# A change to a kernel

A Trainium2 kernel in raw Bass. Each change is traced through the code before it is run; then its result is given, and at the end why.

## The inputs

The reference program's inputs, by name, type and shape:

~~~text
L0_attn_x: float32 [4, 1024, 256]
L0_attn_Wq: float32 [2048, 256]
L0_attn_Wk: float32 [512, 256]
L0_attn_Wv: float32 [512, 256]
L0_attn_Wo: float32 [256, 2048]
L0_ffn_gate_w: float32 [256, 64]
L0_ffn_bias: float32 [64]
L0_ffn_w_gate: float32 [64, 256, 96]
L0_ffn_w_up: float32 [64, 256, 96]
L0_ffn_w_down: float32 [64, 96, 256]
L0_ffn_ws_gate: float32 [256, 96]
L0_ffn_ws_up: float32 [256, 96]
L0_ffn_ws_down: float32 [96, 256]
~~~

## The kernel

This version passes the check below. Parts that the changes do not touch are left out, as marked.

~~~python
from contextlib import ExitStack
import numpy as np
import concourse.bass as bass
from concourse import mybir
F32 = mybir.dt.float32
F32R = mybir.dt.float32r
BF16 = mybir.dt.bfloat16
I32 = mybir.dt.int32
ALU = mybir.AluOpType
ACT = mybir.ActivationFunctionType
AX = mybir.AxisListType
P = 128
B, SEQ, HID = 4, 1024, 256
HEADS, KV_HEADS, HD = 16, 4, 128
GROUP = HEADS // KV_HEADS
NT = SEQ // P
NC = HID // P
EPS = 1e-5
NEG = -1e30
WA = NC * 4 * HD
WB = NC * 2 * HD
WO = GROUP * HID
WPACK = WA + WB + WO
MACROS_PER_GROUP = NT // 2
GROUPS = B * KV_HEADS
MACROS = GROUPS * MACROS_PER_GROUP
ROWS = MACROS * 2 * GROUP
PARTS = 2 * MACROS
ROW_STEPS = ROWS + 6
BATCH_STEPS = ROWS // B
PSLOTS = NT + 1
def big_tile(m):
    return NT - 1 - m
def row_tile(r):
    m = (r // 8) % MACROS_PER_GROUP
    return big_tile(m) if r % 8 < GROUP else m
def row_chunks(r):
    blocks = row_tile(r) + 1
    return [(first, min(4, blocks - first)) for first in range(0, blocks, 4)]
CHUNKS_BEFORE = [0]
for _r in range(ROWS):
    CHUNKS_BEFORE.append(CHUNKS_BEFORE[-1] + len(row_chunks(_r)))
def part_blocks(p):
    return row_tile(4 * p) + 1
def part_slot(p):
    return 0 if p % 2 == 0 else part_blocks(p - 1)
def before_transposes(s):
    m8, e = divmod(s, 8)
    if s >= 0 and e == 1 and m8 >= 1:
        return [("av", 2 * m8 - 1, 2)]
    if s >= 0 and e == 2 and m8 + 1 < MACROS:
        return [("q", m8 + 1, 0)]
    return []
def after_transposes(s):
# ... lines 55 to 71 left out
    if e == 6 and g + 1 < GROUPS:
        out.append(("k" if m < 2 else "v", g + 1, m % 2))
    return out
def units_at(s):
    return before_transposes(s) + after_transposes(s)
FIRST_UNITS = [("xt", 0, u) for u in range(4)] + [("k", 0, 0), ("k", 0, 1), ("q", 0, 0), ("q", 0, 1), ("v", 0, 0), ("v", 0, 1)]
def misc_uses():
    order = list(FIRST_UNITS)
    for s in range(ROW_STEPS):
        order += [u for u in units_at(s) if u[0] != "av"]
    return order
MISC_ORDER = misc_uses()
MISC_AT = {u: n for n, u in enumerate(MISC_ORDER)}
ROPE_AT = {u: n for n, u in enumerate([u for u in MISC_ORDER if u[0] in "qk"])}
V_AT = {u: n for n, u in enumerate([u for u in MISC_ORDER if u[0] == "v"])}
Y_NORM, X1_NORM, X_NORM = 6, 23, 44
STAT_STAGES = 9
def attention(nc, consts, x, wpack, x1_rows, rows, sums):
    with ExitStack() as ctx:
        def sb(name, shape, dt=F32):
            return ctx.enter_context(nc.sbuf_tensor(name, shape, dt))
        def sem(name):
            return ctx.enter_context(nc.semaphore(name))
        ident = sb("ident", [P, P])
        ident_bf = sb("ident_bf", [P, P], BF16)
        mask_bf = sb("mask_bf", [P, P], BF16)
        cosT = sb("cosT", [P, NT, P])
        sinT = sb("sinT", [P, NT, P])
        xT = sb("xT", [P, 2, 2, NC, NT, P], F32R)
        raw_kv = sb("raw_kv", [P, NC, 2 * HD])
        raw_q = sb("raw_q", [P, 2, NC, 2 * HD])
        raw_o = sb("raw_o", [P, GROUP, HID])
        w_kv = sb("w_kv", [P, 2, NC, 2 * HD], F32R)
        w_q = sb("w_q", [P, 2, 2, NC, 2 * HD], F32R)
        w_o = sb("w_o", [P, 2, GROUP, HID], F32R)
        q = sb("q", [P, 2, 2, GROUP, 2, P], F32R)
        kT = sb("kT", [P, 2, 2, SEQ], F32R)
        v = sb("v", [P, 2, 2, NT, HD], F32R)
        probs = sb("probs", [P, 3, SEQ])
        pT = sb("pT", [P, 2, PSLOTS, GROUP, P], F32R)
        avT = sb("avT", [P, 2, GROUP, P], F32R)
        y = sb("y", [P, NT, HID])
        xw = sb("xw", [P, NT, HID])
        xb = sb("xb", [P, NT, HID])
        rope_c = sb("rope_c", [P, 2, 512])
        rope_s = sb("rope_s", [P, 2, 512])
        neg_max = sb("neg_max", [P, 16])
        row_sum = sb("row_sum", [P, 16])
        inv_sum = sb("inv_sum", [P, 16])
        stats, mv = sb("stats", [P, NT, 6]), sb("mv", [P, NT, 2])
        var, rstd, newton = sb("var", [P, NT]), sb("rstd", [P, NT]), sb("newton", [P, NT])
        s_ps = ctx.enter_context(nc.psum_tensor("s_ps", [P, 2, SEQ], F32))
        t_ps = [ctx.enter_context(nc.psum_tensor(f"t_ps{i}", [P, 512], F32)) for i in range(2)]
        av_ps = ctx.enter_context(nc.psum_tensor("av_ps", [P, 512], F32))
        misc_ps = ctx.enter_context(nc.psum_tensor("misc_ps", [P, 512], F32))
        ident_in, tables_in, masks_in = sem("ident_in"), sem("tables_in"), sem("masks_in")
        table_ready, table_read = sem("table_ready"), sem("table_read")
        zeroed, zeros_out = sem("zeroed"), sem("zeros_out")
        kv_in, q_in, o_in = sem("kv_in"), sem("q_in"), sem("o_in")
        kv_hi, kv_lo, wq_hi, wq_lo, o_hi, o_lo = (sem(n) for n in ("kv_hi", "kv_lo", "wq_hi", "wq_lo", "o_hi", "o_lo"))
        xt_ready, xt_hi, xt_lo = sem("xt_ready"), sem("xt_hi"), sem("xt_lo")
        qk_ready, cos_done, swap_done, sin_done, rope_done = (sem(n) for n in ("qk_ready", "cos_done", "swap_done", "sin_done", "rope_done"))
        qk_hi, qk_lo = sem("qk_hi"), sem("qk_lo")
        v_ready, v_hi, v_lo = sem("v_ready"), sem("v_hi"), sem("v_lo")
        scores_ready, max_ready, exp_done = sem("scores_ready"), sem("max_ready"), sem("exp_done")
        inv_ready, y_chain = sem("inv_ready"), sem("y_chain")
        t_ready, t_hi, t_lo = sem("t_ready"), sem("t_hi"), sem("t_lo")
        av_ready, av_hi, av_lo = sem("av_ready"), sem("av_hi"), sem("av_lo")
        out_ready, y_done = sem("out_ready"), sem("y_done")
        chain, settle, rstd_ready, applied = sem("norm_chain"), sem("stats_settled"), sem("rstd_ready"), sem("applied")
        xw_in, xb_in, x1_done, x1_out, x2_out = (sem(n) for n in ("xw_in", "xb_in", "x1_done", "x1_out", "x2_out"))
        block = ctx.enter_context(nc.Block())
        def tiles(a):
            return a.rearrange("(t p) n -> p t n", p=P)
        def pair(a, m):
            return a[:, m:NT - m:NT - 1 - 2 * m]
        def norms_before(kind, b):
            order = [("x", 0)]
            for n in range(B):
                order += ([("x", n + 1)] if n + 1 < B else []) + [("y", n), ("x1", n)]
            return order.index((kind, b))
        def norm_at(s):
            b, at = divmod(s, BATCH_STEPS)
            for first, kind, of in ((Y_NORM, "y", b - 1), (X1_NORM, "x1", b - 1), (X_NORM, "x", b + 1)):
                if 0 <= of < B and first <= at < first + STAT_STAGES + 8:
                    return kind, of, at - first
            return None
        @block.sync
        def _(sp):
# ... lines 161 to 178 left out
            def finished(b):
                sp.wait_ge(x1_done, 4 * (b + 1))
                sp.dma_start(x1_rows[b], xb[:]).then_inc(x1_out, 16)
                sp.wait_ge(applied, 8 * (norms_before("x1", b) + 1))
                sp.dma_start(tiles(rows[b * SEQ:(b + 1) * SEQ, 0:HID]), xw[:]).then_inc(x2_out, 16)
# ... lines 184 to 187 left out
            for group in range(1, GROUPS):
                weights(group)
                b = group // KV_HEADS
                if group % KV_HEADS == 2:
                    if b >= 1:
# ... lines 193 to 195 left out
                        sp.wait_ge(x2_out, 16 * b)
                    else:
                        sp.wait_ge(xt_ready, 4)
                    if b + 1 < B:
                        sp.dma_start(xw[:], tiles(x[b + 1])).then_inc(xw_in, 16)
            finished(B - 1)
            sp.wait_ge(x1_out, 16 * B)
            sp.wait_ge(x2_out, 16 * B)
        @block.tensor
        def _(pe):
            def begin_misc(unit):
                if not MISC_AT[unit]:
                    pe.wait_ge(table_read, 4)
                    return
                kind, of, n = MISC_ORDER[MISC_AT[unit] - 1]
                if kind == "xt":
                    pe.wait_ge(xt_lo, 4 * of + n + 1)
                elif kind in "qk":
                    pe.wait_ge(swap_done, ROPE_AT[kind, of, n] + 1)
                elif kind == "v":
                    pe.wait_ge(v_lo, V_AT[kind, of, n] + 1)
                else:
                    pe.wait_ge(y_done, 2 * of + n + 1)
            def transpose_x(b, u):
                c, half = u % NC, u // NC
                pe.wait_ge(applied, 8 * norms_before("x", b) + 4 * half + 4)
                begin_misc(("xt", b, u))
                for i in range(4):
                    last = pe.transpose(misc_ps[:, i * P:(i + 1) * P], xw[:, 4 * half + i, c * P:(c + 1) * P], ident[:])
                last.then_inc(xt_ready, 1)
            PASSES = [(c, a, s) for c in range(NC) for a, s in ((0, 0), (0, 1), (1, 0))]
            def project_q(macro, half):
                g, m = divmod(macro, MACROS_PER_GROUP)
                b = g // KV_HEADS
                begin_misc(("q", macro, half))
                pe.wait_ge(xt_lo, 4 * (b + 1))
                pe.wait_ge(wq_lo, g + 1)
                for h in range(2):
                    for n, (c, a, s) in enumerate(PASSES):
                        last = pe.matmul(misc_ps[:, h * 256:(h + 1) * 256], w_q[:, s, half, c, h * HD:(h + 1) * HD],
                                         pair(xT[:, b % 2, a, c], m), start=(n == 0), stop=(n == len(PASSES) - 1))
                last.then_inc(qk_ready, 1)
            def project_k(g, u):
                b = g // KV_HEADS
                begin_misc(("k", g, u))
                pe.wait_ge(xt_lo, 4 * (b + 1))
                pe.wait_ge(kv_lo, g + 1)
                for n, (c, a, s) in enumerate(PASSES):
                    last = pe.matmul(misc_ps[:], w_kv[:, s, c, 0:HD], xT[:, b % 2, a, c, 4 * u:4 * u + 4],
                                     start=(n == 0), stop=(n == len(PASSES) - 1))
                last.then_inc(qk_ready, 1)
            def project_v(g, u):
                b = g // KV_HEADS
                begin_misc(("v", g, u))
                pe.wait_ge(xt_lo, 4 * (b + 1))
                pe.wait_ge(kv_lo, g + 1)
                for t in range(4):
                    for n, (c, a, s) in enumerate(PASSES):
                        last = pe.matmul(misc_ps[:, t * HD:(t + 1) * HD], xT[:, b % 2, a, c, 4 * u + t], w_kv[:, s, c, HD:2 * HD],
                                         start=(n == 0), stop=(n == len(PASSES) - 1))
                last.then_inc(v_ready, 1)
            def scores(r):
                macro, e = divmod(r, 8)
                g, h, big = macro // MACROS_PER_GROUP, e % 4, e < 4
                if r >= 2:
                    pe.wait_ge(exp_done, r - 1)
                if big and h % 2 == 0:
                    pe.wait_ge(qk_lo, ROPE_AT["q", macro, h // 2] + 1)
                if macro % MACROS_PER_GROUP == 0 and e == 0:
                    pe.wait_ge(qk_lo, ROPE_AT["k", g, 1] + 1)
                width = (row_tile(r) + 1) * P
                for lo in range(0, width, 512):
                    hi = min(width, lo + 512)
                    out = s_ps[:, r % 2, lo:hi]
                    for n, (a, s) in enumerate(((0, 0), (0, 1), (1, 0))):
                        if n == 2 and hi == width:
                            pe.matmul(s_ps[:, r % 2, width - P:width], ident_bf[:], mask_bf[:], start=False, stop=False)
                        last = pe.matmul(out, q[:, macro % 2, a, h, int(big)], kT[:, g % 2, s, lo:hi], start=(n == 0), stop=(n == 2))
                last.then_inc(scores_ready, 1)
            def transpose_probs(r):
                pe.wait_ge(exp_done, r + 1)
                for u, (first, count) in enumerate(row_chunks(r)):
                    n = CHUNKS_BEFORE[r] + u
                    if n >= 2:
                        pe.wait_ge(t_lo, n - 1)
                    for j in range(count):
                        last = pe.transpose(t_ps[n % 2][:, j * P:(j + 1) * P], probs[:, r % 3, (first + j) * P:(first + j + 1) * P], ident[:])
                    last.then_inc(t_ready, 1)
# ... lines 284 to 299 left out
            def output(p, half):
                g = p // 8
                begin_misc(("out", p, half))
                pe.wait_ge(av_lo, p + 1)
                pe.wait_ge(o_lo, g + 1)
                for h in range(2):
                    for n, (a, s) in enumerate(((0, 0), (0, 1), (1, 0))):
                        last = pe.matmul(misc_ps[:, h * HID:(h + 1) * HID], avT[:, a, 2 * half + h], w_o[:, s, 2 * half + h],
                                         start=(n == 0), stop=(n == 2))
                last.then_inc(out_ready, 1)
            def unit(kind, of, n):
                if kind == "xt":
                    transpose_x(of, n)
                elif kind == "q":
                    project_q(of, n)
                elif kind == "k":
                    project_k(of, n)
                elif kind == "v":
                    project_v(of, n)
                elif kind == "av":
                    attend(of, n)
                else:
                    output(of, n)
            pe.wait_ge(ident_in, 16)
            pe.wait_ge(tables_in, 32)
            for n in range(4):
                if n >= 1:
                    pe.wait_ge(table_read, n)
                for i in range(4):
                    t = 4 * (n % 2) + i
                    last = pe.transpose(misc_ps[:, i * P:(i + 1) * P], probs[:, n // 2, t * P:(t + 1) * P], ident[:])
                last.then_inc(table_ready, 1)
            for u in FIRST_UNITS:
# ... lines 333 to 344 left out
        def _(dve):
            link = Links(dve, chain, 0, 0)
            def norm_stage(kind, b, i):
                src = xb if kind == "x1" else xw
                if i == 0:
                    if kind == "x":
                        dve.wait_ge(xw_in, 16 * (b + 1))
                    elif kind == "y":
                        dve.wait_ge(y_done, 2 * PARTS // B * (b + 1))
                    else:
                        dve.wait_ge(x1_done, 4 * (b + 1))
                if i < 4:
                    for t in (2 * i, 2 * i + 1):
                        last = dve.bn_stats(stats[:, t], src[:, t])
                    if i == 3:
                        link(last)
                        dve.sem_inc(settle, 1)
                elif i == 4:
                    if norms_before(kind, b):
                        dve.wait_ge(applied, 8 * norms_before(kind, b))
                    for t in range(NT):
                        last = dve.bn_aggr(mv[:, t], stats[:, t])
                    link(last)
                elif i == 5:
                    link(dve.tensor_scalar(var[:], mv[:, :, 1], EPS, None, ALU.add))
                    link(dve.tensor_scalar(rstd[:].bitcast(I32), var[:].bitcast(I32), 1, None, ALU.arith_shift_right))
                    link(dve.tensor_scalar(rstd[:].bitcast(I32), rstd[:].bitcast(I32), -1.0, float(0x5F3759DF), ALU.mult, ALU.add))
                elif i < 9:
                    newton_step(dve, link, var, rstd, newton)
                    if i == 8:
                        newton_step(dve, link, var, rstd, newton)
                        dve.sem_inc(rstd_ready, 1)
            def x_low(b, u):
                c, half = u % NC, u // NC
                dve.wait_ge(xt_hi, 4 * b + u + 1)
                hi, lo = (xT[:, b % 2, s, c, 4 * half:4 * half + 4] for s in range(2))
                dve.tensor_tensor(lo, misc_ps[:].rearrange("p (t n) -> p t n", n=P), hi.bitcast(F32), ALU.subtract).then_inc(xt_lo, 1)
            def rope_cos(kind, of, half):
                n = ROPE_AT[kind, of, half]
                dve.wait_ge(qk_ready, n + 1)
                if n >= 2:
                    dve.wait_ge(qk_lo, n - 1)
                if kind == "q":
                    table = pair(cosT, of % MACROS_PER_GROUP).unsqueeze(1).broadcast_to([P, 2, 2, P])
                    shape = lambda a: a.rearrange("p (h t n) -> p h t n", h=2, t=2)
                else:
                    table = cosT[:, 4 * half:4 * half + 4]
                    shape = lambda a: a.rearrange("p (t n) -> p t n", n=P)
                dve.tensor_tensor(shape(rope_c[:, n % 2]), shape(misc_ps[:]), table, ALU.mult).then_inc(cos_done, 1)
            def v_low(g, u):
                n = V_AT["v", g, u]
                dve.wait_ge(v_hi, n + 1)
                hi, lo = (v[:, g % 2, s, 4 * u:4 * u + 4] for s in range(2))
                dve.tensor_tensor(lo, misc_ps[:].rearrange("p (t n) -> p t n", n=HD), hi.bitcast(F32), ALU.subtract).then_inc(v_lo, 1)
            def row_max(r):
                dve.wait_ge(scores_ready, r + 1)
                dve.reduce_max(neg_max[:, r % 16:r % 16 + 1], s_ps[:, r % 2, 0:(row_tile(r) + 1) * P], AX.X, negate=True).then_inc(max_ready, 1)
            def inverse(p):
                at = slice(4 * p % 16, 4 * p % 16 + 4)
                dve.wait_ge(exp_done, 4 * p + 4)
                dve.reciprocal(inv_sum[:, at], row_sum[:, at]).then_inc(inv_ready, 1)
            def probs_low(r):
                slot = part_slot(r // 4)
                for u, (first, count) in enumerate(row_chunks(r)):
                    n = CHUNKS_BEFORE[r] + u
                    dve.wait_ge(t_hi, n + 1)
                    hi, lo = (pT[:, s, slot + first:slot + first + count, r % 4] for s in range(2))
                    dve.tensor_tensor(lo, t_ps[n % 2][:, 0:count * P].rearrange("p (j n) -> p j n", n=P),
                                      hi.bitcast(F32), ALU.subtract).then_inc(t_lo, 1)
            def attended_low(p):
                dve.wait_ge(av_hi, p + 1)
                dve.tensor_tensor(avT[:, 1], av_ps[:].rearrange("p (h n) -> p h n", n=P), avT[:, 0].bitcast(F32), ALU.subtract).then_inc(av_lo, 1)
            def add_output(p, half):
                g, t = p // 8, row_tile(4 * p)
                dve.wait_ge(out_ready, 2 * p + half + 1)
                dve.wait_ge(inv_ready, p + 1)
                if p == 0:
                    dve.wait_ge(zeros_out, 16 * (B + 3))
                if half:
                    dve.wait_ge(y_done, 2 * p + 1)
                elif g % KV_HEADS:
                    dve.wait_ge(y_done, 2 * p - 14)
                if g % KV_HEADS == KV_HEADS - 1 and p % 8 == 0 and half:
                    if g + 1 < GROUPS:
                        dve.wait_ge(xt_ready, 4 * (g // KV_HEADS + 2))
                    else:
                        dve.wait_ge(x2_out, 16 * (B - 1))
                for h in range(2):
                    src = misc_ps[:, h * HID:(h + 1) * HID]
                    inv = inv_sum[:, (4 * p + 2 * half + h) % 16:(4 * p + 2 * half + h) % 16 + 1]
                    target = xw if g % KV_HEADS == KV_HEADS - 1 and half and h else y
                    if h:
                        dve.wait_ge(y_chain, 2 * p + half + 1)
                    if g % KV_HEADS == 0 and half == 0 and h == 0:
                        last = dve.tensor_scalar(y[:, t], src, inv, None, ALU.mult)
                    else:
                        last = dve.scalar_tensor_tensor(target[:, t], src, inv, y[:, t], ALU.mult, ALU.add)
                    last.then_inc(y_done if h else y_chain, 1)
            def unit(kind, of, n):
                if kind == "xt":
                    x_low(of, n)
                elif kind in "qk":
                    rope_cos(kind, of, n)
                elif kind == "v":
                    v_low(of, n)
                elif kind == "av":
                    if n:
                        inverse(of)
                        attended_low(of)
                else:
                    add_output(of, n)
            for n in range(2):
                dve.wait_ge(table_ready, n + 1)
                dve.tensor_copy(cosT[:, 4 * n:4 * n + 4], misc_ps[:].rearrange("p (t n) -> p t n", n=P)).then_inc(table_read, 1)
            for i in range(STAT_STAGES):
                norm_stage("x", 0, i)
            for u in FIRST_UNITS:
                unit(*u)
            for s in range(-1, ROW_STEPS):
                if s + 1 < ROWS:
                    row_max(s + 1)
                if 1 <= s <= ROWS:
# ... lines 467 to 473 left out
                norm = norm_at(s)
                if norm and norm[2] < STAT_STAGES:
                    norm_stage(*norm)
        @block.scalar
        def _(act):
            def x_high(b, u):
                c, half = u % NC, u // NC
                act.wait_ge(xt_ready, 4 * b + u + 1)
                if b >= 2:
                    act.wait_ge(qk_ready, ROPE_AT["q", 16 * (b - 1) - 1, 1] + 1)
                    act.wait_ge(v_ready, 8 * (b - 1))
                act.activation(xT[:, b % 2, 0, c, 4 * half:4 * half + 4], misc_ps[:].rearrange("p (t n) -> p t n", n=P), ACT.Copy).then_inc(xt_hi, 1)
            def rope_swap(kind, of, half):
                n = ROPE_AT[kind, of, half]
                act.wait_ge(cos_done, n + 1)
                act.activation(rope_s[0:64, n % 2], misc_ps[64:128], ACT.Copy)
                act.activation(rope_s[64:128, n % 2], misc_ps[0:64], ACT.Copy).then_inc(swap_done, 1)
            def rope_high(kind, of, half):
                n = ROPE_AT[kind, of, half]
                act.wait_ge(rope_done, n + 1)
                if kind == "q":
                    if of >= 2:
                        act.wait_ge(scores_ready, 8 * (of - 1))
                    hi = q[:, of % 2, 0, 2 * half:2 * half + 2]
                    act.activation(hi, rope_c[:, n % 2].rearrange("p (h t n) -> p h t n", h=2, t=2), ACT.Copy).then_inc(qk_hi, 1)
                else:
                    if of >= 2:
                        act.wait_ge(scores_ready, 32 * (of - 1))
                    act.activation(kT[:, of % 2, 0, 512 * half:512 * half + 512], rope_c[:, n % 2], ACT.Copy).then_inc(qk_hi, 1)
            def v_high(g, u):
                act.wait_ge(v_ready, V_AT["v", g, u] + 1)
                if g >= 2:
                    act.wait_ge(av_ready, 8 * (g - 1))
                act.activation(v[:, g % 2, 0, 4 * u:4 * u + 4], misc_ps[:].rearrange("p (t n) -> p t n", n=HD), ACT.Copy).then_inc(v_hi, 1)
            def exponentials(r):
                width = (row_tile(r) + 1) * P
                act.wait_ge(max_ready, r + 1)
                if r >= 3:
                    act.wait_ge(t_ready, CHUNKS_BEFORE[r - 2])
                else:
                    act.wait_ge(table_ready, 4)
                act.activation(probs[:, r % 3, 0:width], s_ps[:, r % 2, 0:width], ACT.Exp, bias=neg_max[:, r % 16:r % 16 + 1],
                               accum_out=row_sum[:, r % 16:r % 16 + 1]).then_inc(exp_done, 1)
            def probs_high(r):
                p = r // 4
                slot = part_slot(p)
                if r % 4 == 0 and p - p % 2 > 0:
                    act.wait_ge(av_ready, p - p % 2)
                for u, (first, count) in enumerate(row_chunks(r)):
                    n = CHUNKS_BEFORE[r] + u
                    act.wait_ge(t_ready, n + 1)
                    act.activation(pT[:, 0, slot + first:slot + first + count, r % 4],
                                   t_ps[n % 2][:, 0:count * P].rearrange("p (j n) -> p j n", n=P), ACT.Copy).then_inc(t_hi, 1)
            def attended_high(p):
                act.wait_ge(av_ready, p + 1)
                if p:
                    act.wait_ge(out_ready, 2 * p)
                act.activation(avT[:, 0], av_ps[:].rearrange("p (h n) -> p h n", n=P), ACT.Copy).then_inc(av_hi, 1)
            def split_kv(g):
                act.wait_ge(kv_in, 16 * (g + 1))
                if g:
                    act.wait_ge(v_ready, 2 * g)
                act.activation(w_kv[:, 0], raw_kv[:], ACT.Copy).then_inc(kv_hi, 1)
            def split_q(g):
                act.wait_ge(q_in, 32 * (g + 1))
                if g:
                    act.wait_ge(qk_ready, ROPE_AT["q", 4 * g - 1, 1] + 1)
                act.activation(w_q[:, 0], raw_q[:], ACT.Copy).then_inc(wq_hi, 1)
            def split_o(g):
                act.wait_ge(o_in, 16 * (g + 1))
                if g:
                    act.wait_ge(out_ready, 16 * g)
                act.activation(w_o[:, 0], raw_o[:], ACT.Copy).then_inc(o_hi, 1)
            def unit(kind, of, n):
                if kind == "xt":
                    x_high(of, n)
                elif kind in "qk":
                    rope_swap(kind, of, n)
                elif kind == "v":
                    v_high(of, n)
                elif kind == "av" and n:
                    attended_high(of)
            split_kv(0)
            split_q(0)
            for n in range(2):
                act.wait_ge(table_ready, 2 + n + 1)
                act.activation(sinT[0:64, 4 * n:4 * n + 4], misc_ps[64:128].rearrange("p (t n) -> p t n", n=P), ACT.Copy)
                act.activation(sinT[64:128, 4 * n:4 * n + 4], misc_ps[0:64].rearrange("p (t n) -> p t n", n=P), ACT.Copy).then_inc(table_read, 1)
            for u in FIRST_UNITS:
                unit(*u)
                if u[0] in "qk":
                    rope_high(*u)
            split_o(0)
            for s in range(-1, ROW_STEPS):
                if 1 <= s <= ROWS:
                    probs_high(s - 1)
                if s + 1 < ROWS:
                    exponentials(s + 1)
                for u in units_at(s):
                    unit(*u)
                for u in units_at(s - 2):
                    if u[0] in "qk":
                        rope_high(*u)
                macro, e = divmod(s, 8)
                g, m = divmod(macro, MACROS_PER_GROUP)
                if s >= 0 and g + 1 < GROUPS:
                    if (m, e) == (0, 1):
                        split_kv(g + 1)
                    if (m, e) == (2, 6):
                        split_q(g + 1)
                if 1 <= g < GROUPS and (m, e) == (0, 5):
                    split_o(g)
        @block.gpsimd
        def _(pool):
            def rope_add(kind, of, half):
                n = ROPE_AT[kind, of, half]
                if kind == "q":
                    table = pair(sinT, of % MACROS_PER_GROUP).unsqueeze(1).broadcast_to([P, 2, 2, P])
                    at = rope_s[:, n % 2].rearrange("p (h t n) -> p h t n", h=2, t=2)
                else:
                    table = sinT[:, 4 * half:4 * half + 4]
                    at = rope_s[:, n % 2].rearrange("p (t n) -> p t n", n=P)
                pool.wait_ge(swap_done, n + 1)
                pool.tensor_tensor(at, at, table, ALU.mult).then_inc(sin_done, 1)
                pool.wait_ge(sin_done, n + 1)
                pool.tensor_tensor(rope_c[:, n % 2], rope_c[:, n % 2], rope_s[:, n % 2], ALU.add).then_inc(rope_done, 1)
            def rope_low(kind, of, half):
                n = ROPE_AT[kind, of, half]
                pool.wait_ge(qk_hi, n + 1)
                if kind == "q":
                    hi, lo = (q[:, of % 2, s, 2 * half:2 * half + 2] for s in range(2))
                    src = rope_c[:, n % 2].rearrange("p (h t n) -> p h t n", h=2, t=2)
                else:
                    hi, lo = (kT[:, of % 2, s, 512 * half:512 * half + 512] for s in range(2))
                    src = rope_c[:, n % 2]
                pool.tensor_tensor(lo, src, hi.bitcast(F32), ALU.subtract).then_inc(qk_lo, 1)
            def split_kv(g):
                pool.wait_ge(kv_hi, g + 1)
                pool.tensor_tensor(w_kv[:, 1], raw_kv[:], w_kv[:, 0].bitcast(F32), ALU.subtract).then_inc(kv_lo, 1)
            def split_q(g):
                pool.wait_ge(wq_hi, g + 1)
                flat = lambda a: a.rearrange("p a c n -> p (a c n)")
                pool.tensor_tensor(flat(w_q[:, 1]), flat(raw_q[:]), flat(w_q[:, 0]).bitcast(F32), ALU.subtract).then_inc(wq_lo, 1)
            def split_o(g):
                pool.wait_ge(o_hi, g + 1)
                pool.tensor_tensor(w_o[:, 1], raw_o[:], w_o[:, 0].bitcast(F32), ALU.subtract).then_inc(o_lo, 1)
            def apply(kind, b, i):
                n = norms_before(kind, b)
                pool.wait_ge(rstd_ready, n + 1)
                src = xb if kind == "x1" else xw
                for t in (2 * i, 2 * i + 1):
                    if kind == "x1" and t == 0:
                        pool.wait_ge(x1_done, 4 * (b + 1))
                    pool.tensor_scalar(xw[:, t], src[:, t], mv[:, t, 0:1], rstd[:, t:t + 1], ALU.subtract, ALU.mult).then_inc(applied, 1)
            def residual(b, i):
                pool.wait_ge(applied, 8 * norms_before("y", b) + 2 * i + 2)
                if i == 0:
                    pool.wait_ge(xb_in, 16 * (b + 1))
                pool.tensor_tensor(xb[:, 2 * i:2 * i + 2], xb[:, 2 * i:2 * i + 2], xw[:, 2 * i:2 * i + 2], ALU.add).then_inc(x1_done, 1)
            def norm_stage(kind, b, i):
                i -= STAT_STAGES
                if kind == "y":
                    if i % 2 == 0:
                        apply(kind, b, i // 2)
                    else:
                        residual(b, i // 2)
                elif i < 4:
                    apply(kind, b, i)
            split_kv(0)
# ... lines 643 to 653 left out
            for u in FIRST_UNITS:
                if u[0] in "qk":
                    rope_add(*u)
                    rope_low(*u)
            split_o(0)
            for s in range(-1, ROW_STEPS):
                for u in units_at(s - 3):
                    if u[0] in "qk":
                        rope_low(*u)
                for u in units_at(s - 1):
                    if u[0] in "qk":
                        rope_add(*u)
                macro, e = divmod(s, 8)
# ... lines 667 to 682 left out
TRASH = 48
EXPERTS, TOP, FF = 64, 6, 96
GROUPS_R, TOP_GROUPS = 8, 4
SLOTS = 48
SCALE = 2.5
TOKENS = B * SEQ
BLOCKS = EXPERTS * SLOTS // P
ROW = HID + EXPERTS
RSQRT_STEPS = 4
SELECT_LINKS, PLACE_LINKS = 25, 4
class Links:
    def __init__(self, eng, semaphore, turn, per_turn):
        self.eng, self.semaphore, self.turn, self.per_turn, self.n = eng, semaphore, turn, per_turn, 0
    def __call__(self, instruction):
        instruction.then_inc(self.semaphore, 1)
        self.n += 1
        self.eng.wait_ge(self.semaphore, self.turn * self.per_turn + self.n)
def newton_step(dve, link, var, guess, a):
    link(dve.tensor_tensor(a[:], guess[:], guess[:], ALU.mult))
    link(dve.tensor_tensor(a[:], a[:], var[:], ALU.mult))
    link(dve.tensor_scalar(a[:], a[:], -0.5, 1.5, ALU.mult, ALU.add))
    link(dve.tensor_tensor(guess[:], guess[:], a[:], ALU.mult))
def layer_norm(dve, link, out, src, tmp, settled):
    stats, mv, var, guess, a = tmp
    tiles = src.shape[1]
# ... lines 708 to 722 left out
def route(nc, consts, rows, y_rows, slot_info):
    with ExitStack() as ctx:
        def sb(name, shape, dt=F32):
            return ctx.enter_context(nc.sbuf_tensor("r_" + name, shape, dt))
        def sem(name):
            return ctx.enter_context(nc.semaphore("r_" + name))
        def psum(name):
            return ctx.enter_context(nc.psum_tensor("r_" + name, [P, 512], F32))
# ... lines 731 to 754 left out
        before = sb("before", [P, EXPERTS])
# ... lines 756 to 777 left out
        FIRST = ((ident, "ident"), (gate_w, "gate_w"), (bias, "bias"), (ws_in, "ws_in"), (lower, "lower"))
        LATE = ((ones, "ones"), (tri, "tri"), (ws_down, "ws_down"), (token, "token"), (slot_c, "slot_c"))
        HALVES = SEQ // 512
        T_UNITS, D_UNITS = 2 * NC, NT // 2
        def later(b):
            return not isinstance(b, int) or b > 0
        def batch_rows(table, b):
            at = slice(b * SEQ, (b + 1) * SEQ) if isinstance(b, int) else bass.ds(b * SEQ, SEQ)
            return table[at]
        tiles = lambda a: a.rearrange("(t p) n -> p t n", p=P)
        def program(eng, begin, place, rest):
            begin(0)
            rest(0)
            with eng.Fori(0, B - 1) as b:
                begin(b + 1)
                place(b)
                rest(b + 1)
            place(B - 1)
        @block.sync
        def _(sp):
            def load(b):
                sp.dma_start(x2[:], tiles(batch_rows(rows, b)[:, 0:HID])).then_inc(x2_in, 16)
            def store(b):
                sp.wait_ge(down_read, b * D_UNITS + D_UNITS)
                sp.dma_start(tiles(batch_rows(y_rows, b)), y_s[:]).then_inc(y_out, 16)
                sp.wait_ge(row_done, b + 1)
                sp.dma_start(tiles(batch_rows(rows, b)[:, HID:ROW]), row_w[:]).then_inc(row_out, 16)
# ... lines 805 to 819 left out
        def _(dve):
            def settled():
                dve.sem_inc(waited, 1)
            def shared(b, link, half):
                cols = slice(512 * half, 512 * half + 512)
                dve.wait_ge(gate_tanh, b * HALVES + half + 1)
                link(dve.scalar_tensor_tensor(act_s[:, cols], th_s[:, cols], 1.0, gate_ps[0:FF], ALU.add, ALU.mult))
                dve.wait_ge(up_ready, b * HALVES + half + 1)
                if later(b):
                    dve.wait_ge(down_ready, b * D_UNITS)
                dve.scalar_tensor_tensor(h_s[:, cols], act_s[:, cols], 0.5, up_ps[0:FF], ALU.mult, ALU.mult).then_inc(h_done, 1)
            def select(b):
                link = Links(dve, select_chain, b, SELECT_LINKS)
# ... lines 833 to 879 left out
                dve.tensor_tensor(row_w[:], weight[:], weight_inv[:].unsqueeze(2).broadcast_to([P, NT, EXPERTS]),
                                  ALU.mult).then_inc(row_done, 1)
                assert link.n == SELECT_LINKS, link.n
            def place(b):
# ... lines 884 to 911 left out
        def _(act):
            def begin(b):
                for u in range(T_UNITS):
                    c, half = u % 2, u // 2
                    act.wait_ge(t_ready, b * T_UNITS + u + 1)
                    act.activation(x2T[:, c, 512 * half:512 * half + 512], t_ps[u % 2][:], ACT.Copy).then_inc(t_read, 1)
                act.wait_ge(logits_ready, b + 1)
                act.activation(th[:], logit_ps[:].rearrange("p (t e) -> p t e", t=NT), ACT.Tanh, scale=0.5).then_inc(tanh_done, 1)
            def rest(b):
                for half in range(HALVES):
                    act.wait_ge(gate_ready, b * HALVES + half + 1)
                    act.activation(th_s[:, 512 * half:512 * half + 512], gate_ps[0:FF], ACT.Tanh, scale=0.5).then_inc(gate_tanh, 1)
                if later(b):
                    act.wait_ge(y_out, b * 16)
                for u in range(D_UNITS):
                    act.wait_ge(down_ready, b * D_UNITS + u + 1)
                    act.activation(y_s[:, 2 * u:2 * u + 2], down_ps[:].rearrange("p (t n) -> p t n", t=2), ACT.Copy).then_inc(down_read, 1)
            program(act, begin, lambda b: None, rest)
        @block.tensor
# ... lines 931 to 946 left out
            def place(b):
                for t in range(NT):
                    pe.wait_ge(hot_done, b * NT + t + 1)
                    for n in range(BLOCKS):
                        at = b * (4 * NT) + 4 * t
                        last = pe.matmul(info_ps[:, 3 * n:3 * n + 3], one_hot[:, t % 2, 2 * n:2 * n + 2].rearrange("p c e -> p (c e)"),
                                         token[:, at:at + 3] if isinstance(b, int) else token[:, bass.ds(at, 3)],
                                         start=False, stop=True, skip_group_check=True)
                    last.then_inc(hot_used, 1)
# ... lines 956 to 985 left out
def experts(nc, consts, rows, slot_info, slot_rows, slot_weights, expert_w, sums):
    with ExitStack() as ctx:
        def sb(name, shape, dt=F32):
            return ctx.enter_context(nc.sbuf_tensor("e_" + name, shape, dt))
        def sem(name):
            return ctx.enter_context(nc.semaphore("e_" + name))
        def psum(name):
            return ctx.enter_context(nc.psum_tensor("e_" + name, [P, 512], F32))
        TURN = 8
        N_TURNS = EXPERTS // TURN
        PACK_IN, PACK = 2 * NC * FF, 2 * NC * FF + HID
        GATHERS = 6
# ... lines 998 to 1027 left out
        UNITS_T = 2 * BLOCKS // 4
        def later(i):
            return not isinstance(i, int) or i > 0
        def column(a, i):
            return a[:, i:i + 1] if isinstance(i, int) else a[:, bass.ds(i, 1)]
        @block.sync
        def _(sp):
            for dst, src in ((ident, consts["ident"]), (diag, consts["diag"]), (trash, consts["trash"]), (info, slot_info)):
                sp.dma_start(dst[:], src).then_inc(consts_in, 16)
            def load(e, parity):
                w = expert_w[bass.ds(e, TURN)] if not isinstance(e, int) else expert_w[e:e + TURN]
                sp.dma_start(w_in[:, parity], w[:, :, 0:PACK_IN].rearrange("e p n -> p e n")).then_inc(wi_in[parity], 16)
                sp.dma_start(w_down[:, parity], w[:, 0:FF, PACK_IN:PACK].rearrange("e p n -> p e n")).then_inc(wd_in[parity], 16)
# ... lines 1041 to 1054 left out
        def _(pool):
# ... lines 1056 to 1060 left out
            for e in range(EXPERTS):
# ... lines 1062 to 1065 left out
                pool.indirect_dma_start(sums[e % 2], bass.IndirectOffsetOnAxis(dest[:, e:e + 1], 0), y[:, (e // TURN) % 2, e % TURN], None,
                                        bounds_check=TOKENS + TRASH - 1, compute_op=ALU.add).then_inc(added[e % 2], 16)
            for i in range(2):
                pool.wait_ge(added[i], 16 * EXPERTS // 2)
        @block.vector
        def _(dve):
# ... lines 1072 to 1082 left out
            link(dve.tensor_tensor(own_w[:], gathered[:, :, HID:ROW], diag[:].unsqueeze(1).broadcast_to([P, BLOCKS, EXPERTS]), ALU.mult))
            dve.tensor_reduce(w_slot[:], own_w[:], AX.X, ALU.add).then_inc(w_ready, 1)
            dve.wait_ge(by_slot_ready, 2)
            dve.tensor_copy(w_by_slot[:], up_ps[0:BLOCKS, 0:P]).then_inc(by_slot_done, 1)
            def hidden(i):
                dve.wait_ge(tanh_done, i + 1)
                dve.scalar_tensor_tensor(a[:], th[:], 1.0, gate_ps[0:FF, 0:TURN * SLOTS], ALU.add, ALU.mult).then_inc(chain, 1)
                dve.wait_ge(chain, i + 6)
                dve.wait_ge(up_ready, i + 1)
                if later(i):
                    dve.wait_ge(y_ready, i * (TURN // 2))
                dve.scalar_tensor_tensor(h[:], a[:], 0.5, up_ps[0:FF, 0:TURN * SLOTS], ALU.mult, ALU.mult).then_inc(h_done, 1)
            hidden(0)
            with dve.Fori(0, N_TURNS - 1) as i:
                hidden(i + 1)
        @block.scalar
        def _(act):
            for u in range(UNITS_T):
                act.wait_ge(t_ready, u + 1)
                c, n = u % 2, 4 * (u // 2)
                act.activation(xsT[:, c, :, 2 * n:2 * n + 8].rearrange("p e c -> p c e"),
                               t_ps[u % 2][:].rearrange("p (c e) -> p c e", e=EXPERTS), ACT.Copy).then_inc(t_read, 1)
            act.wait_ge(dest_in, 32)
            def two_turns(i):
# ... lines 1107 to 1167 left out
def finish(nc, x1_rows, sums, out):
    with ExitStack() as ctx:
        def sb(name, shape, dt=F32):
            return ctx.enter_context(nc.sbuf_tensor("f_" + name, shape, dt))
        def sem(name):
            return ctx.enter_context(nc.semaphore("f_" + name))
# ... lines 1174 to 1180 left out
        def _(sp):
            for b in range(B):
                sp.dma_start(m0[:, b], tiles(sums[0][b * SEQ:(b + 1) * SEQ])).then_inc(loaded[b], 16)
                sp.dma_start(m1[:, b], tiles(sums[1][b * SEQ:(b + 1) * SEQ])).then_inc(loaded[b], 16)
                sp.dma_start(x1[:, b], x1_rows[b]).then_inc(loaded[b], 16)
            for b in range(B):
                sp.wait_ge(done, b + 1)
                sp.dma_start(out[b].rearrange("(t p) n -> p t n", p=P), x1[:, b]).then_inc(stored, 16)
            sp.wait_ge(stored, 16 * B)
        @block.gpsimd
        def _(pool):
            for b in range(B):
                pool.wait_ge(loaded[b], 48)
                pool.tensor_tensor(m0[:, b], m0[:, b], m1[:, b], ALU.add).then_inc(summed, 1)
        @block.vector
        def _(dve):
            link = Links(dve, chain, 0, 0)
            for b in range(B):
                dve.wait_ge(summed, b + 1)
                layer_norm(dve, link, m0[:, b], m0[:, b], tmp, lambda: None)
                dve.tensor_tensor(x1[:, b], x1[:, b], m0[:, b], ALU.add).then_inc(done, 1)
def build(nc, args, out):
    x, wpack = args["x"], args["wpack"]
    x1_rows = nc.dram_tensor("x1_rows", (B, P, NT, HID), F32).ap()
    rows = nc.dram_tensor("rows", (TOKENS + TRASH, ROW), F32).ap()
    sums = [nc.dram_tensor(f"sums{i}", (TOKENS + TRASH, HID), F32).ap() for i in range(2)]
    slot_info = nc.dram_tensor("slot_info", (P, BLOCKS, 3), F32).ap()
    slot_rows = nc.dram_tensor("slot_rows", (EXPERTS * SLOTS,), I32).ap()
    slot_weights = nc.dram_tensor("slot_weights", (EXPERTS * SLOTS,), F32).ap()
    attention(nc, args, x, wpack, x1_rows, rows, sums)
    route(nc, args, rows, sums[0], slot_info)
    experts(nc, args, rows, slot_info, slot_rows, slot_weights, args["expert_w"], sums)
    finish(nc, x1_rows, sums, out)
# ... lines 1214 to 1216 left out
    def halves(w):
        return w.reshape(-1, HD // 2, 2, HID).transpose(0, 2, 1, 3).reshape(-1, HD, HID)
# ... lines 1219 to 1223 left out
        at = a.reshape(-1, NC, P).transpose(2, 1, 0).reshape(P, -1)
# ... lines 1225 to 1258 left out
def kernel(**inputs):
    import concourse.bacc as _bacc
    from concourse.bass_utils import run_bass_kernel_spmd as _run
    nc = _bacc.Bacc("TRN2", target_bir_lowering=False, num_devices=1)
    arrays = lay_out(inputs)
    args = {n: nc.dram_tensor(f"in_{n}", a.shape, mybir.dt.from_np(a.dtype), kind="ExternalInput").ap()
            for n, a in arrays.items()}
    out = nc.dram_tensor("out", (B, SEQ, HID), F32, kind="ExternalOutput").ap()
    build(nc, args, out)
    r = _run(nc, [{f"in_{n}": a for n, a in arrays.items()}], core_ids=[0])
    return np.asarray(r.results[0]["out"])
~~~

## The check

Each version is built for the chip and then run in the instruction-level simulator with its race detector on. The run must end, and the outputs must be finite and agree with the reference within bounds. A version can fail by a data race, a semaphore race, a deadlock, NaN or inf, wrong values, a read of memory that it has not written, or a refusal by the build. The simulator fills memory that was never written with NaN and refuses most reads of bytes that still belong to an earlier tile.

## Change 1, to the kernel above

~~~diff
--- before.py
+++ after.py
@@ -113,8 +113,8 @@
         y = sb("y", [P, NT, HID])
         xw = sb("xw", [P, NT, HID])
         xb = sb("xb", [P, NT, HID])
-        rope_c = sb("rope_c", [P, 2, 512])
-        rope_s = sb("rope_s", [P, 2, 512])
+        raw = sb("raw", [P, 2, 512])
+        cosed, rope = sb("cosed", [P, 512]), sb("rope", [P, 512])
         neg_max = sb("neg_max", [P, 16])
         row_sum = sb("row_sum", [P, 16])
         inv_sum = sb("inv_sum", [P, 16])
@@ -130,7 +130,7 @@
         kv_in, q_in, o_in = sem("kv_in"), sem("q_in"), sem("o_in")
         kv_hi, kv_lo, wq_hi, wq_lo, o_hi, o_lo = (sem(n) for n in ("kv_hi", "kv_lo", "wq_hi", "wq_lo", "o_hi", "o_lo"))
         xt_ready, xt_hi, xt_lo = sem("xt_ready"), sem("xt_hi"), sem("xt_lo")
-        qk_ready, cos_done, swap_done, sin_done, rope_done = (sem(n) for n in ("qk_ready", "cos_done", "swap_done", "sin_done", "rope_done"))
+        qk_ready, raw_done, sin_done, cos_done, rope_done = (sem(n) for n in ("qk_ready", "raw_done", "sin_done", "cos_done", "rope_done"))
         qk_hi, qk_lo = sem("qk_hi"), sem("qk_lo")
         v_ready, v_hi, v_lo = sem("v_ready"), sem("v_hi"), sem("v_lo")
         scores_ready, max_ready, exp_done = sem("scores_ready"), sem("max_ready"), sem("exp_done")
@@ -211,7 +211,7 @@
                 if kind == "xt":
                     pe.wait_ge(xt_lo, 4 * of + n + 1)
                 elif kind in "qk":
-                    pe.wait_ge(swap_done, ROPE_AT[kind, of, n] + 1)
+                    pe.wait_ge(raw_done, ROPE_AT[kind, of, n] + 1)
                 elif kind == "v":
                     pe.wait_ge(v_lo, V_AT[kind, of, n] + 1)
                 else:
@@ -379,18 +379,6 @@
                 dve.wait_ge(xt_hi, 4 * b + u + 1)
                 hi, lo = (xT[:, b % 2, s, c, 4 * half:4 * half + 4] for s in range(2))
                 dve.tensor_tensor(lo, misc_ps[:].rearrange("p (t n) -> p t n", n=P), hi.bitcast(F32), ALU.subtract).then_inc(xt_lo, 1)
-            def rope_cos(kind, of, half):
-                n = ROPE_AT[kind, of, half]
-                dve.wait_ge(qk_ready, n + 1)
-                if n >= 2:
-                    dve.wait_ge(qk_lo, n - 1)
-                if kind == "q":
-                    table = pair(cosT, of % MACROS_PER_GROUP).unsqueeze(1).broadcast_to([P, 2, 2, P])
-                    shape = lambda a: a.rearrange("p (h t n) -> p h t n", h=2, t=2)
-                else:
-                    table = cosT[:, 4 * half:4 * half + 4]
-                    shape = lambda a: a.rearrange("p (t n) -> p t n", n=P)
-                dve.tensor_tensor(shape(rope_c[:, n % 2]), shape(misc_ps[:]), table, ALU.mult).then_inc(cos_done, 1)
             def v_low(g, u):
                 n = V_AT["v", g, u]
                 dve.wait_ge(v_hi, n + 1)
@@ -443,15 +431,13 @@
             def unit(kind, of, n):
                 if kind == "xt":
                     x_low(of, n)
-                elif kind in "qk":
-                    rope_cos(kind, of, n)
                 elif kind == "v":
                     v_low(of, n)
                 elif kind == "av":
                     if n:
                         inverse(of)
                         attended_low(of)
-                else:
+                elif kind == "out":
                     add_output(of, n)
             for n in range(2):
                 dve.wait_ge(table_ready, n + 1)
@@ -483,11 +469,12 @@
                     act.wait_ge(qk_ready, ROPE_AT["q", 16 * (b - 1) - 1, 1] + 1)
                     act.wait_ge(v_ready, 8 * (b - 1))
                 act.activation(xT[:, b % 2, 0, c, 4 * half:4 * half + 4], misc_ps[:].rearrange("p (t n) -> p t n", n=P), ACT.Copy).then_inc(xt_hi, 1)
-            def rope_swap(kind, of, half):
+            def raw_copy(kind, of, half):
                 n = ROPE_AT[kind, of, half]
-                act.wait_ge(cos_done, n + 1)
-                act.activation(rope_s[0:64, n % 2], misc_ps[64:128], ACT.Copy)
-                act.activation(rope_s[64:128, n % 2], misc_ps[0:64], ACT.Copy).then_inc(swap_done, 1)
+                act.wait_ge(qk_ready, n + 1)
+                if n >= 2:
+                    act.wait_ge(qk_lo, n - 1)
+                act.activation(raw[:, n % 2], misc_ps[:], ACT.Copy).then_inc(raw_done, 1)
             def rope_high(kind, of, half):
                 n = ROPE_AT[kind, of, half]
                 act.wait_ge(rope_done, n + 1)
@@ -495,11 +482,11 @@
                     if of >= 2:
                         act.wait_ge(scores_ready, 8 * (of - 1))
                     hi = q[:, of % 2, 0, 2 * half:2 * half + 2]
-                    act.activation(hi, rope_c[:, n % 2].rearrange("p (h t n) -> p h t n", h=2, t=2), ACT.Copy).then_inc(qk_hi, 1)
+                    act.activation(hi, raw[:, n % 2].rearrange("p (h t n) -> p h t n", h=2, t=2), ACT.Copy).then_inc(qk_hi, 1)
                 else:
                     if of >= 2:
                         act.wait_ge(scores_ready, 32 * (of - 1))
-                    act.activation(kT[:, of % 2, 0, 512 * half:512 * half + 512], rope_c[:, n % 2], ACT.Copy).then_inc(qk_hi, 1)
+                    act.activation(kT[:, of % 2, 0, 512 * half:512 * half + 512], raw[:, n % 2], ACT.Copy).then_inc(qk_hi, 1)
             def v_high(g, u):
                 act.wait_ge(v_ready, V_AT["v", g, u] + 1)
                 if g >= 2:
@@ -548,7 +535,7 @@
                 if kind == "xt":
                     x_high(of, n)
                 elif kind in "qk":
-                    rope_swap(kind, of, n)
+                    raw_copy(kind, of, n)
                 elif kind == "v":
                     v_high(of, n)
                 elif kind == "av" and n:
@@ -557,8 +544,7 @@
             split_q(0)
             for n in range(2):
                 act.wait_ge(table_ready, 2 + n + 1)
-                act.activation(sinT[0:64, 4 * n:4 * n + 4], misc_ps[64:128].rearrange("p (t n) -> p t n", n=P), ACT.Copy)
-                act.activation(sinT[64:128, 4 * n:4 * n + 4], misc_ps[0:64].rearrange("p (t n) -> p t n", n=P), ACT.Copy).then_inc(table_read, 1)
+                act.activation(sinT[:, 4 * n:4 * n + 4], misc_ps[:].rearrange("p (t n) -> p t n", n=P), ACT.Copy).then_inc(table_read, 1)
             for u in FIRST_UNITS:
                 unit(*u)
                 if u[0] in "qk":
@@ -588,24 +574,30 @@
             def rope_add(kind, of, half):
                 n = ROPE_AT[kind, of, half]
                 if kind == "q":
-                    table = pair(sinT, of % MACROS_PER_GROUP).unsqueeze(1).broadcast_to([P, 2, 2, P])
-                    at = rope_s[:, n % 2].rearrange("p (h t n) -> p h t n", h=2, t=2)
+                    m = of % MACROS_PER_GROUP
+                    table = lambda a, lo, hi: pair(a[lo:hi], m).unsqueeze(1).broadcast_to([hi - lo, 2, 2, P])
+                    shape = lambda a: a.rearrange("p (h t n) -> p h t n", h=2, t=2)
                 else:
-                    table = sinT[:, 4 * half:4 * half + 4]
-                    at = rope_s[:, n % 2].rearrange("p (t n) -> p t n", n=P)
-                pool.wait_ge(swap_done, n + 1)
-                pool.tensor_tensor(at, at, table, ALU.mult).then_inc(sin_done, 1)
-                pool.wait_ge(sin_done, n + 1)
-                pool.tensor_tensor(rope_c[:, n % 2], rope_c[:, n % 2], rope_s[:, n % 2], ALU.add).then_inc(rope_done, 1)
+                    table = lambda a, lo, hi: a[lo:hi, 4 * half:4 * half + 4]
+                    shape = lambda a: a.rearrange("p (t n) -> p t n", n=P)
+                pool.wait_ge(raw_done, n + 1)
+                if n:
+                    pool.wait_ge(rope_done, n)
+                pool.tensor_tensor(shape(cosed[:]), shape(raw[:, n % 2]), table(cosT, 0, P), ALU.mult).then_inc(cos_done, 1)
+                pool.wait_ge(cos_done, n + 1)
+                for lo, hi in ((0, 64), (64, 128)):
+                    pool.tensor_tensor(shape(rope[64 - lo:128 - lo]), shape(raw[lo:hi, n % 2]), table(sinT, lo, hi), ALU.mult).then_inc(sin_done, 1)
+                pool.wait_ge(sin_done, 2 * n + 2)
+                pool.tensor_tensor(raw[:, n % 2], cosed[:], rope[:], ALU.add).then_inc(rope_done, 1)
             def rope_low(kind, of, half):
                 n = ROPE_AT[kind, of, half]
                 pool.wait_ge(qk_hi, n + 1)
                 if kind == "q":
                     hi, lo = (q[:, of % 2, s, 2 * half:2 * half + 2] for s in range(2))
-                    src = rope_c[:, n % 2].rearrange("p (h t n) -> p h t n", h=2, t=2)
+                    src = raw[:, n % 2].rearrange("p (h t n) -> p h t n", h=2, t=2)
                 else:
                     hi, lo = (kT[:, of % 2, s, 512 * half:512 * half + 512] for s in range(2))
-                    src = rope_c[:, n % 2]
+                    src = raw[:, n % 2]
                 pool.tensor_tensor(lo, src, hi.bitcast(F32), ALU.subtract).then_inc(qk_lo, 1)
             def split_kv(g):
                 pool.wait_ge(kv_hi, g + 1)
~~~

### Trace

1. Hunks in order.
- Buffers: `rope_c`, `rope_s` (each [P,2,512]) become `raw` [P,2,512], `cosed` and `rope` [P,512].
- Semaphores: `swap_done` goes and `raw_done` comes; `cos_done`, `sin_done`, `rope_done` stay under the same names.
- PE `begin_misc`: after a q or k unit it waits on `raw_done`.
- DVE: `rope_cos` is removed, and the `unit` dispatch loses "qk" and names "out".
- ACT: `rope_swap` becomes `raw_copy`; `rope_high` reads `raw`; `sinT` is copied without the half swap.
- Pool: `rope_add` does the cos product, two shifted sin products and the sum into `raw`; `rope_low` reads `raw`.

2. Space. Before: 2·512·4 twice, 8192 bytes per partition. After: 4096 + 2048 + 2048 = 8192. No growth.

3. Arithmetic. Before, `sinT[0:64]` held table rows 64:128, and `rope_s[0:64]` held projection rows 64:128, so rows 0:64 received raw[64:128]·sin[64:128]. Now `lo=64, hi=128` gives `rope[0:64]` = `raw[64:128]`·`sinT[64:128]`, with `sinT` unswapped, so the same product. `lo=0` gives `rope[64:128]` = `raw[0:64]`·`sinT[0:64]`, again matching the old lower half. The two slices cover all 128 rows of `rope`. Then `raw = cosed + rope`. The formula is unchanged.

4. Shapes. For k, `shape(cosed[:])` is [128,4,128] and `cosT[0:128, 4*half:4*half+4]` is [128,4,128]. The sin operands are [64,4,128]. For q, `shape` gives [128,2,2,128], or [64,2,2,128] for a half. `pair(a[lo:hi], m)` with m=0 selects 0:8:7, tiles 0 and 7; m=3 selects 3:5:1, tiles 3 and 4. Broadcasting to `[hi - lo, 2, 2, P]` agrees. The lambdas are called inside the same call that binds `m` and `half`.

5. Operand legality on Pool. The inputs of each sin product start on one partition, 0 or 64, while the output starts at 64 or 0. Is an output shifted by 64 partitions legal on Pool? The skill's GPSIMD page says that core k serves its 16 partitions; it does not say whether the output's start may differ from the input's. The access pattern itself steps one row in dim 0 and starts on a quadrant edge. This remains the least supported operand of the change.

6. Pool's own ordering, unit n. The GPSIMD page warns that consecutive Pool instructions do not order the cores, so `rope` rows written with a shift must be waited on.
- `pool.wait_ge(sin_done, 2 * n + 2)`: each unit adds two increments. n=0 waits 2, n=1 waits 4, n=159 waits 320 (64 macros × 2 plus 16 groups × 2 = 160 units). Earlier units contribute exactly 2n, so the value is met only after both products of n.
- `cos_done, n + 1`: one increment per unit. It stands before the sin products, so the cos read of `raw` is finished before the sum overwrites `raw`.
- Both sin reads of `raw` are finished by the `sin_done` wait.
- Reuse of the single `cosed` and `rope`: `if n: pool.wait_ge(rope_done, n)` requires the sum of n-1, their last reader. For n=1 it is 1, for n=159 it is 159.
The single buffering is covered.

7. `raw` slot reuse. Slot n%2 is last read by `rope_high` and `rope_low` of n-2. `raw_copy` has `act.wait_ge(qk_lo, n - 1)`: n=2 waits 1, the low of unit 0. That low came after `qk_hi` 1, hence after ACT's high read. The copy's writes cannot pass either reader. In the other direction `rope_add` waits `raw_done, n + 1`, and `rope_high` waits `rope_done, n + 1`, so the sum precedes the high copy; `rope_low` waits `qk_hi, n + 1` behind it.

8. `cosT` gets a new reader. DVE writes it with `table_read` increments; Pool now reads it with no direct wait. Can Pool read early? `raw_done` 1 follows ACT's `qk_ready` 1, which follows PE's `project_k`. PE's first misc unit, xt 0 0, runs `pe.wait_ge(table_read, 4)`. The four increments are two of DVE and two of ACT, so `cosT` and `sinT` are both complete before any `raw_done`. The edge is transitive through semaphores.

9. Count of `table_read`. ACT formerly made two copies per n with the increment on the second; now it makes one with the increment. The total is still 4. PE's waits of 1 and 2 are met by DVE's increments: ACT waits `table_ready` 3, which PE gives only after `table_read` 2. No mixing of increments.

10. `misc_ps` reuse. Formerly DVE's cos product and ACT's two copies read the bank, and `swap_done` covered both. Now ACT's one copy is the only reader, and `raw_done` is on it. PE's `begin_misc` waits ROPE_AT + 1, the exact unit. The previous unit, if v, xt or out, is waited on through `v_lo`, `xt_lo` or `y_done` as before. PE and ACT cannot meet in the bank.

11. Waits removed with `rope_cos`: DVE no longer waits on `qk_ready` or `qk_lo`. Does another DVE write lean on them? `x_low` waits `xt_hi`, behind ACT's `qk_ready` and `v_ready` waits on the reused `xT`. `v_low` waits `v_hi`, behind `av_ready`. `probs_low` waits `t_hi`, and `attended_low` waits `av_hi`, behind `out_ready`. `add_output` into `xw` waits `xt_ready` or `x2_out` itself. None used the removed waits.

12. Deadlock. ACT now waits directly on `qk_lo` n-1 in `raw_copy`, while `rope_high` of earlier units comes two steps later on the same engine. If unit n-2 were only two steps earlier, its high would lie behind this wait. `after_transposes` is partly left out, so spacing cannot be counted fully. The old `rope_swap`, however, waited `cos_done` n+1, which DVE gave only after `qk_lo` n-1; ACT at the same program position already needed the same event. The new graph drops DVE from that path and adds no edge beyond it. In the first units each high directly follows its copy: k 0 0 goes copy, add, high, low; q 0 0 (n=2) waits `qk_lo` 1, given by Pool's low of unit 0. Pool's new `rope_done` wait concerns its own earlier instruction, and units are visited in ROPE_AT order.

13. Dispatch on DVE: kinds are xt, q, k, v, av, out. With `elif kind == "out"` q and k fall through to nothing, instead of reaching `add_output`. No printed use of `swap_done`, `rope_c` or `rope_s` survives.

14. Weighing. Every count, slot and alias closes, and the arithmetic is the same. The riskiest new access is Pool's shifted write of `rope` read by other cores; `pool.wait_ge(sin_done, 2 * n + 2)` closes the ordering, leaving only the shifted operand's legality as residual doubt. The forecast is a pass.

Verdict before the run: it passes the check (chance of passing: 88 in 100).

### Result

The version passed the check. It also gave the right result on a Trainium2 chip.

## Why change 1 passed

A near version failed with a data race:

~~~text
RaceCondition: Serialization hazard (Pool instruction with Q7 core 4 writing SBUF partitions 64-79 then Pool instruction with Q7 core 0 writing SBUF partitions 64-79): the earlier instruction is Pool instruction #28 and engine Pool is only synchronized with Pool instructions through #27 when the current instruction issues; two Q7 cores both reading, or both writing, the same 16 SBUF partitions at the same time can corrupt data and hang the Pool engine (seen on trn2 hardware). Make the Pool engine wait for the earlier instruction's completion before it issues the current one.
Earlier instruction:
[cut]
~~~

From that version to this one:

~~~diff
--- before.py
+++ after.py
@@ -115,5 +115,5 @@
         xb = sb("xb", [P, NT, HID])
         raw = sb("raw", [P, 2, 512])
-        rope = sb("rope", [P, 512])
+        cosed, rope = sb("cosed", [P, 512]), sb("rope", [P, 512])
         neg_max = sb("neg_max", [P, 16])
         row_sum = sb("row_sum", [P, 16])
@@ -584,10 +584,10 @@
                 if n:
                     pool.wait_ge(rope_done, n)
+                pool.tensor_tensor(shape(cosed[:]), shape(raw[:, n % 2]), table(cosT, 0, P), ALU.mult).then_inc(cos_done, 1)
+                pool.wait_ge(cos_done, n + 1)
                 for lo, hi in ((0, 64), (64, 128)):
                     pool.tensor_tensor(shape(rope[64 - lo:128 - lo]), shape(raw[lo:hi, n % 2]), table(sinT, lo, hi), ALU.mult).then_inc(sin_done, 1)
                 pool.wait_ge(sin_done, 2 * n + 2)
-                pool.tensor_tensor(shape(raw[:, n % 2]), shape(raw[:, n % 2]), table(cosT, 0, P), ALU.mult).then_inc(cos_done, 1)
-                pool.wait_ge(cos_done, n + 1)
-                pool.tensor_tensor(raw[:, n % 2], raw[:, n % 2], rope[:], ALU.add).then_inc(rope_done, 1)
+                pool.tensor_tensor(raw[:, n % 2], cosed[:], rope[:], ALU.add).then_inc(rope_done, 1)
             def rope_low(kind, of, half):
                 n = ROPE_AT[kind, of, half]
~~~

The change could most easily have broken at Pool's first shifted product. With `lo` = 0 it writes `rope[64:128]`, and Q7 cores count from the operand's start, so core 0 writes partitions 64-79. A full-width Pool instruction starting at 0 has core 4 writing those partitions. The GPSIMD page says consecutive Pool instructions are no barrier between cores; the message adds that two cores must not read, or write, the same 16 partitions together.

`pool.wait_ge(cos_done, n + 1)` keeps this right. The full-width product into `cosed` runs first. Each core takes instructions in order, so its completion on all cores means every earlier Pool compute instruction has finished too. Only then do the shifted products start.

The near version put the products before the cos product. Only `raw_done` and `rope_done` waits stood ahead, and neither covers an unwaited full-width instruction just before, such as a split or `rope_low`. The message shows core 4 then core 0 writing 64-79, synchronized only through #27. Which instruction #28 is was cut; it is likely one of these.

Between the two products core k touches the same blocks, and `pool.wait_ge(sin_done, 2 * n + 2)` holds the full-width sum behind them.

The trace in hindsight. The forecast was right, but the deciding line was credited only with data order. Step 6 found the `cos_done` wait "before the sin products", yet explained it by the cos read of `raw`; it did not test the preceding full-width Pool instruction.

Step 14 is false in "leaving only the shifted operand's legality as residual doubt": core 0 against core 4 on partitions 64-79 was open too, and `pool.wait_ge(cos_done, n + 1)` closes it. The near version kept the `sin_done` wait and still raced.

The result settles step 5's doubt over an output shifted by 64 partitions, in the simulator and on the chip. Step 12 leaned on the left-out `after_transposes`, and the pass removes the deadlock doubt. Other counts, 160 units and 320, recompute.

To carry over. When a Pool instruction has an operand starting at a partition other than 0, map Q7 cores from each operand's start and check that a completion wait or an explicit drain separates it from every other Pool instruction in which a different core also reads, or also writes, the same 16 partitions, even where no data is shared.
